# Causal multi-head attention and gated feed-forward layer with layer norms

A Trainium2 kernel in raw Bass, and a series of changes to it. Each change is traced through the code, then its result is given.

The kernel runs one transformer layer over four sequences of 1024 tokens. Each trip `n` of the inner loop handles two head pairs in sixteen steps: the tensor block forms scores, transposes probabilities and multiplies by values, the scalar block applies `Exp` and copies PSUM, the vector block takes row maxima and normalises, and the gpsimd block splits fp32 data into fp16 high and low parts. Projections and output transposes are spread over the steps as tasks that pass through `misc`, `stage` and a split. After four trips the tensor block projects `oT_hi` and `oT_lo` into `scores` in two halves, and layer norms, the feed-forward part and the store of `res` follow. Semaphores with counts computed from `seq`, `n` and the step order all of it, some of them seeded before the loop.

## The inputs

The reference program's inputs, by name, type and shape:

~~~text
L0_attn_x: float32 [4, 1024, 128]
L0_attn_wq: float32 [16, 64, 128]
L0_attn_wk: float32 [16, 64, 128]
L0_attn_wv: float32 [16, 64, 128]
L0_attn_wo: float32 [128, 1024]
L0_ffn_w_gate: int32 [384, 128]
L0_ffn_w_up: int32 [384, 128]
L0_ffn_w_down: int32 [128, 384]
~~~

## The kernel

This version passes the check below.

~~~python
import numpy as np
import concourse.bass as bass
import concourse.mybir as mybir
from concourse.alu_op_type import AluOpType as ALU
from contextlib import ExitStack
F32 = mybir.dt.float32
F16 = mybir.dt.float16
BF16 = mybir.dt.bfloat16
I32 = mybir.dt.int32
ACT = mybir.ActivationFunctionType
AX_X = mybir.AxisListType.X
P = 128
SEQS, SEQ, DIM = 4, 1024, 128
HEADS, HEAD = 16, 64
HID = 384
PAIRS = HEADS // 2
BLOCKS = SEQ // P
CH = 512
HB = HID // P
EPS = 1e-5
W_SCALE = 64.0
Q_EVAC = 1.0 / (W_SCALE * 8)
K_EVAC = 1.0 / W_SCALE
ATT_EPS = EPS * (W_SCALE * W_SCALE) ** 2
FFN_DIV = 127.0
def step_groups(i):
    blocks = [(h, t) for h in range(2) for t in range(i + 1)]
    return [blocks[c:c + 4] for c in range(0, len(blocks), 4)]
STEPS = 2 * BLOCKS
GROUPS = [(s, blk) for s in range(STEPS) for blk in step_groups(s % BLOCKS)]
NG = len(GROUPS)
STEP_GROUPS = [[g for g in range(NG) if GROUPS[g][0] == s] for s in range(STEPS)]
POOL_GROUPS = [g for g in range(NG) if g % 4 == 2]
LAG = 1
BODY_TASKS = [
    ("q", 0, 0), None, ("k", 0, 0), ("v", 0, 0), ("q", 0, 1), ("o", 0, 0), ("k", 0, 1), ("v", 0, 1),
    ("q", 1, 0), ("o", 0, 1), ("k", 1, 0), ("v", 1, 0), ("q", 1, 1), ("o", 1, 0), ("k", 1, 1), ("v", 1, 1),
    ("o", 1, 1),
]
TASK_NO = {t: n for n, t in enumerate([t for t in BODY_TASKS if t])}
BODY_TASK_COUNT = len(TASK_NO)
W_TASKS = 8 + 3
X_TASKS = SEQS * SEQ // CH
FIRST_TASKS = 6
PRE_TASKS = W_TASKS + X_TASKS + FIRST_TASKS
FFN_TASKS = 2
def build(nc, x, wq, wk, wv, wo, wg, wu, wd, out):
    ctx = ExitStack()
    def sb(name, shape, dt):
        return ctx.enter_context(nc.sbuf_tensor(name, shape, dt))
    def pb(name, shape, dt):
        return ctx.enter_context(nc.psum_tensor(name, shape, dt))
    def sem(name):
        return ctx.enter_context(nc.semaphore(name))
    with ctx:
        x_sb = sb("x_sb", [P, SEQS * BLOCKS, DIM], F32)
        xT_hi = sb("xT_hi", [P, SEQS * SEQ], F16)
        xT_lo = sb("xT_lo", [P, SEQS * SEQ], F16)
        f_int = sb("f_int", [P, 3, HB * P], I32)
        wT_hi = sb("wT_hi", [P, 4, PAIRS * P], F16)
        wT_lo = sb("wT_lo", [P, 4, PAIRS * P], F16)
        fT = sb("fT", [P, 3, HB * P], F16)
        ident = sb("ident", [P, P], F32)
        ident_bf = sb("ident_bf", [P, P], BF16)
        causal = sb("causal", [P, P], BF16)
        zeros = sb("zeros", [P, CH], F16)
        minus_half = sb("minus_half", [P, 8], F32)
        q_hi = sb("q_hi", [P, 2, SEQ], F16)
        q_lo = sb("q_lo", [P, 2, SEQ], F16)
        k_hi = sb("k_hi", [P, 2, SEQ], F16)
        k_lo = sb("k_lo", [P, 2, SEQ], F16)
        v_hi = sb("v_hi", [P, 2, SEQ], F16)
        v_lo = sb("v_lo", [P, 2, SEQ], F16)
        probs = sb("probs", [P, 2, 2, SEQ], F32)
        negmax = sb("negmax", [P, 4, 2], F32)
        rowsum = sb("rowsum", [P, 4, 2], F32)
        recip = sb("recip", [P, 4, 2], F32)
        pT_hi = sb("pT_hi", [P, 4, CH], F16)
        pT_lo = sb("pT_lo", [P, 4, CH], F16)
        pT_f = sb("pT_f", [P, 2, CH], F32)
        o_n = sb("o_n", [P, BLOCKS, P], F32)
        stage = sb("stage", [P, 2, CH], F32)
        oT_hi = sb("oT_hi", [P, PAIRS * SEQ], F16)
        oT_lo = sb("oT_lo", [P, PAIRS * SEQ], F16)
        w_raw = oT_hi[:, :].bitcast(F32).rearrange("p (w r d) -> p w r d", w=4, r=PAIRS)
        f_raw = oT_lo[:, 0:2 * 3 * HB * P].bitcast(F32).rearrange("p (w c) -> p w c", w=3)
        bst = sb("bst", [P, 8, 6], F32)
        mv = sb("mv", [P, 8, 2], F32)
        veps = sb("veps", [P, 8], F32)
        rstd = sb("rstd", [P, 8], F32)
        yn = sb("yn", [P, 8, DIM], F32)
        x1 = sb("x1", [P, 8, DIM], F32)
        x1n = sb("x1n", [P, 8, DIM], F32)
        x1T_hi = sb("x1T_hi", [P, SEQ], F16)
        x1T_lo = sb("x1T_lo", [P, SEQ], F16)
        e_f = sb("e_f", [P, 2, CH], F32)
        d_f = sb("d_f", [P, 2, CH], F32)
        r_f = sb("r_f", [P, 2, CH], F32)
        g_f = sb("g_f", [P, 2, CH], F32)
        h_f = sb("h_f", [P, 2, CH], F32)
        h_hi = sb("h_hi", [P, 2, HB, CH], F16)
        h_lo = sb("h_lo", [P, 2, HB, CH], F16)
        res = sb("res", [P, 8, DIM], F32)
        scores = pb("scores", [P, 2, SEQ], F32)
        pT = pb("pT", [P, 2, CH], F32)
        o_ps = pb("o_ps", [P, CH], F32)
        misc = pb("misc", [P, CH], F32)
        dma_w = sem("dma_w")
        dma_f = sem("dma_f")
        dma_x = [sem(f"dma_x{i}") for i in range(4)]
        dma_out = sem("dma_out")
        const_made = sem("const_made")
        const_ready = sem("const_ready")
        f_cast = sem("f_cast")
        ln_x_stats = sem("ln_x_stats")
        ln_x_aggr = sem("ln_x_aggr")
        ln_x_veps = sem("ln_x_veps")
        ln_x_rstd = sem("ln_x_rstd")
        ln_x_done = sem("ln_x_done")
        bank_filled = sem("bank_filled")
        staged = sem("staged")
        hi_split = sem("hi_split")
        split_done = sem("split_done")
        scores_ready = sem("scores_ready")
        max_ready = sem("max_ready")
        probs_ready = sem("probs_ready")
        pT_filled = sem("pT_filled")
        pT_copied = sem("pT_copied")
        lo_by_vector = sem("lo_by_vector")
        lo_by_pool = sem("lo_by_pool")
        pv_done = sem("pv_done")
        recip_ready = sem("recip_ready")
        o_ready = sem("o_ready")
        y_ready = sem("y_ready")
        st1, ag1, ve1, rs1, yn1_done, x1_done = [sem(n) for n in ("st1", "ag1", "ve1", "rs1", "yn1_done", "x1_done")]
        st2, ag2, ve2, rs2, x1n_done = [sem(n) for n in ("st2", "ag2", "ve2", "rs2", "x1n_done")]
        st3, ag3, ve3, rs3, yn3_done, res_done = [sem(n) for n in ("st3", "ag3", "ve3", "rs3", "yn3_done", "res_done")]
        gu_ready, e_ready, d_ready, r_ready, g_ready, h_ready, hh_ready, hl_ready, z_ready = [sem(n) for n in (
            "gu_ready", "e_ready", "d_ready", "r_ready", "g_ready", "h_ready", "hh_ready", "hl_ready", "z_ready")]
        held = sem("held")
        RING = 4
        def task_count(n, seq, t):
            return n * BODY_TASK_COUNT + seq * FFN_TASKS + (PRE_TASKS + t + 1)
        pool_before = [len([q for q in POOL_GROUPS if q < g]) for g in range(NG + 1)]
        vec_before = [g - pool_before[g] for g in range(NG + 1)]
        def hi_count(n, seq, pools, tasks):
            return n * (len(POOL_GROUPS) + BODY_TASK_COUNT) + seq * FFN_TASKS + (PRE_HI + pools + tasks)
        PRE_HI = PRE_TASKS - 3
        def group_lo_ready(eng, n, g, before=0):
            if g < 0:
                g += NG
                if g in POOL_GROUPS:
                    eng.wait_ge(lo_by_pool, n * len(POOL_GROUPS) + (pool_before[g + 1] - len(POOL_GROUPS)) + 2)
                else:
                    eng.wait_ge(lo_by_vector, n * (NG - len(POOL_GROUPS)) + (vec_before[g + 1] - vec_before[NG]) + 2)
            elif g in POOL_GROUPS:
                eng.wait_ge(lo_by_pool, n * len(POOL_GROUPS) + pool_before[g + 1] + 2)
            else:
                eng.wait_ge(lo_by_vector, n * (NG - len(POOL_GROUPS)) + vec_before[g + 1] + 2)
        def hold(eng, semaphore, count):
            eng.wait_ge(semaphore, count)
            eng.sem_inc(held, 1)
        block = ctx.enter_context(nc.Block())
        @block.sync
        def _(sp):
            xv = x.rearrange("b (k p) d -> p (b k) d", p=P)
            for i in range(4):
                sp.dma_start(x_sb[:, i * 8:(i + 1) * 8, :], xv[:, i * 8:(i + 1) * 8, :]).then_inc(dma_x[i], 16)
                if i == 0:
                    for w, src in enumerate((wq, wk, wv)):
                        sp.dma_start(w_raw[:, w, :, :],
                                     src.rearrange("(r a) e d -> (a e) r d", a=2)).then_inc(dma_w, 16)
                    sp.dma_start(w_raw[:, 3, :, :], wo.rearrange("d (r c) -> d r c", c=P)).then_inc(dma_w, 16)
                    sp.dma_start(f_int[:, 0, :].rearrange("p (r d) -> p r d", d=DIM),
                                 wg.rearrange("(r p) d -> p r d", p=P)).then_inc(dma_f, 16)
                    sp.dma_start(f_int[:, 1, :].rearrange("p (r d) -> p r d", d=DIM),
                                 wu.rearrange("(r p) d -> p r d", p=P)).then_inc(dma_f, 16)
                    sp.dma_start(f_int[:, 2, :], wd).then_inc(dma_f, 16)
            with sp.Fori(0, SEQS) as seq:
                sp.wait_ge(res_done, seq * 2 + 2)
                sp.dma_start(out[bass.ds(seq, 1), :, :].rearrange("b (k p) d -> p (b k) d", p=P),
                             res[:, :, :]).then_inc(dma_out, 16)
            sp.wait_ge(dma_out, 16 * SEQS)
        @block.tensor
        def _(pe):
            mm = nc.tensor.matmul
            def task(count, before, fill):
                if before is not None:
                    pe.wait_ge(staged, before)
                fill().then_inc(bank_filled, 1)
            def transposes(srcs):
                def fill():
                    for c, s in enumerate(srcs):
                        last = nc.tensor.transpose(misc[:, c * P:(c + 1) * P], s, ident[:, :])
                    return last
                return fill
            def proj(kind, pair, seq, half):
                col = pair * P
                def fill():
                    if kind != "v":
                        w = "qk".index(kind)
                        rhs = (xT_hi[:, bass.ds(seq * SEQ + half * CH, CH)], xT_lo[:, bass.ds(seq * SEQ + half * CH, CH)])
                        lhs = (wT_hi[:, w, bass.ds(col, P)], wT_lo[:, w, bass.ds(col, P)])
                        mm(misc[:, :], lhs[0], rhs[0], start=True, stop=False)
                        mm(misc[:, :], lhs[0], rhs[1], start=False, stop=False)
                        return mm(misc[:, :], lhs[1], rhs[0], start=False, stop=True)
                    for c in range(4):
                        o = misc[:, c * P:(c + 1) * P]
                        tok = bass.ds(seq * SEQ + half * CH + c * P, P)
                        mm(o, xT_hi[:, tok], wT_hi[:, 2, bass.ds(col, P)], start=True, stop=False)
                        mm(o, xT_hi[:, tok], wT_lo[:, 2, bass.ds(col, P)], start=False, stop=False)
                        last = mm(o, xT_lo[:, tok], wT_hi[:, 2, bass.ds(col, P)], start=False, stop=True)
                    return last
                return fill
            def step_scores(s):
                buf, i = (s // BLOCKS) % 2, s % BLOCKS
                keys = (i + 1) * P
                qs = slice(i * P, (i + 1) * P)
                for c0 in range(0, keys, CH):
                    c1 = min(c0 + CH, keys)
                    last_chunk = c1 == keys
                    for n, (a, b) in enumerate(((q_hi, k_hi), (q_hi, k_lo), (q_lo, k_hi))):
                        for h in range(2):
                            r = slice(h * HEAD, (h + 1) * HEAD)
                            last = mm(scores[:, h, c0:c1], a[r, buf, qs], b[r, buf, c0:c1], start=(n == 0),
                                      stop=(n == 2 and not last_chunk))
                    if last_chunk:
                        for h in range(2):
                            mm(scores[:, h, i * P:keys], ident_bf[:, :], causal[:, :], start=False,
                               stop=True).then_inc(scores_ready, 1)
            done = 0
            pe.wait_ge(const_ready, 1)
            pe.wait_ge(dma_w, 64)
            for w in range(4):
                for half in range(2):
                    task(None, done if done else None, transposes(
                        [w_raw[:, w, half * 4 + c, :] for c in range(4)]))
                    done += 1
            pe.wait_ge(f_cast, 3)
            for f in range(3):
                task(None, done, transposes([f_raw[:, f, c * P:(c + 1) * P] for c in range(HB)]))
                done += 1
            for g in range(X_TASKS):
                pe.wait_ge(ln_x_done, g + 1)
                task(None, done, transposes([x1n[:, (g % 2) * 4 + c, :] for c in range(4)]))
                done += 1
            pe.wait_ge(split_done, W_TASKS + X_TASKS)
            for kind, half in (("q", 0), ("k", 0), ("v", 0), ("q", 1), ("k", 1), ("v", 1)):
                task(None, done, proj(kind, 0, 0, half))
                done += 1
            pe.wait_ge(split_done, PRE_TASKS - 4)
            step_scores(0)
            pe.sem_inc(pv_done, RING)
            pe.sem_inc(lo_by_vector, 2)
            pe.sem_inc(lo_by_pool, 2)
            pe.sem_inc(pT_copied, 2)
            with pe.Fori(0, SEQS) as seq:
                with pe.Fori(0, SEQS) as j:
                    n = pe.snap(seq * 4 + j)
                    task_no = 0
                    def pv(g):
                        s, blocks = GROUPS[g]
                        buf, i = (s // BLOCKS) % 2, s % BLOCKS
                        group_lo_ready(pe, n, g)
                        if g == STEP_GROUPS[s][0]:
                            pe.wait_ge(o_ready, n * STEPS + s)
                        for c, (h, t) in enumerate(blocks):
                            o = o_ps[:, h * HEAD:(h + 1) * HEAD]
                            col = slice(c * P, (c + 1) * P)
                            vs = slice(t * P + h * HEAD, t * P + (h + 1) * HEAD)
                            mm(o, pT_hi[:, g % RING, col], v_hi[:, buf, vs], start=(t == 0), stop=False)
                            mm(o, pT_hi[:, g % RING, col], v_lo[:, buf, vs], start=False, stop=False)
                            last = mm(o, pT_lo[:, g % RING, col], v_hi[:, buf, vs], start=False, stop=(t == i))
                        last.then_inc(pv_done, 1)
                    for s in range(STEPS):
                        u, i = s // BLOCKS, s % BLOCKS
                        nxt = s + 1
                        if nxt % BLOCKS == 0:
                            pe.wait_ge(split_done, task_count(n, seq, TASK_NO[("k", u, 0)]))
                        if nxt % BLOCKS == 4:
                            if u == 0:
                                pe.wait_ge(split_done, task_count(n, seq, -1))
                            else:
                                pe.wait_ge(split_done, task_count(n, seq, TASK_NO[("k", 0, 1)]))
                        pe.wait_ge(probs_ready, n * 2 * STEPS + (2 * s + 2))
                        step_scores(nxt)
                        t = BODY_TASKS[s]
                        if t:
                            kind, uu, half = t
                            if kind == "o":
                                pe.wait_ge(o_ready, n * STEPS + (uu * BLOCKS + half * 4 + 4))
                                fill = transposes([o_n[:, half * 4 + c, :] for c in range(4)])
                            else:
                                gp = n * 2 + (u + 1)
                                fill = proj(kind, gp % PAIRS, (gp // PAIRS) % SEQS, half)
                            task(None, task_count(n, seq, task_no - 1), fill)
                            task_no += 1
                        if i == 0 and s == 0:
                            pe.wait_ge(split_done, task_count(n, seq, -1))
                        if i == 0 and s == BLOCKS:
                            pe.wait_ge(split_done, task_count(n, seq, TASK_NO[("v", 0, 1)]))
                        for g in STEP_GROUPS[s]:
                            if g % BLOCKS >= 0:
                                pe.wait_ge(probs_ready, n * 2 * STEPS + (2 * s + 1 + GROUPS[g][1][-1][0]))
                            prev = g - 2
                            if (prev % NG) in POOL_GROUPS:
                                pe.wait_ge(pT_copied, n * NG + (prev + 1 + 2))
                            else:
                                group_lo_ready(pe, n, prev)
                            for c, (h, t) in enumerate(GROUPS[g][1]):
                                last = nc.tensor.transpose(pT[:, g % 2, c * P:(c + 1) * P],
                                                           probs[:, s % 2, h, t * P:(t + 1) * P], ident[:, :])
                            last.then_inc(pT_filled, 1)
                            if g >= LAG:
                                pv(g - LAG)
                    for g in range(NG - LAG, NG):
                        pv(g)
                    pe.wait_ge(o_ready, n * STEPS + STEPS)
                    task(None, task_count(n, seq, task_no - 1), transposes([o_n[:, 4 + c, :] for c in range(4)]))
                    task_no += 1
                    assert task_no == BODY_TASK_COUNT
                nb = pe.snap(seq * 4 + 4)
                pe.wait_ge(split_done, nb * BODY_TASK_COUNT + seq * FFN_TASKS + PRE_TASKS)
                pe.wait_ge(probs_ready, nb * 2 * STEPS + 2)
                for half in range(2):
                    for c in range(4):
                        tok = half * CH + c * P
                        o = scores[:, 0, half * CH + c * P:half * CH + (c + 1) * P]
                        for r in range(PAIRS):
                            w = slice(r * P, (r + 1) * P)
                            a = slice(r * SEQ + tok, r * SEQ + tok + P)
                            mm(o, oT_hi[:, a], wT_hi[:, 3, w], start=(r == 0), stop=False)
                            mm(o, oT_hi[:, a], wT_lo[:, 3, w], start=False, stop=False)
                            last = mm(o, oT_lo[:, a], wT_hi[:, 3, w], start=False, stop=(r == PAIRS - 1))
                    last.then_inc(y_ready, 1)
                for half in range(2):
                    pe.wait_ge(x1n_done, seq * 2 + half + 1)
                    task(None, nb * BODY_TASK_COUNT + seq * FFN_TASKS + (PRE_TASKS + half),
                         transposes([x1n[:, half * 4 + c, :] for c in range(4)]))
                for c in range(2 * HB):
                    half, hb = c // HB, c % HB
                    bank = 1 - c % 2
                    if hb == 0:
                        pe.wait_ge(split_done, nb * BODY_TASK_COUNT + seq * FFN_TASKS + (PRE_TASKS + half + 1))
                    if c >= 2:
                        pe.wait_ge(h_ready, seq * 2 * HB + c - 1)
                    elif c == 1:
                        pe.wait_ge(yn1_done, seq * 2 + 2)
                    for m in range(2):
                        o = scores[:, bank, m * CH:(m + 1) * CH]
                        w = fT[:, m, hb * P:(hb + 1) * P]
                        mm(o, w, x1T_hi[:, half * CH:(half + 1) * CH], start=True, stop=False)
                        last = mm(o, w, x1T_lo[:, half * CH:(half + 1) * CH], start=False, stop=True)
                    last.then_inc(gu_ready, 1)
                for half in range(2):
                    pe.wait_ge(hl_ready, seq * 2 * HB + (half + 1) * HB)
                    for c in range(4):
                        o = pT[:, half, c * P:(c + 1) * P]
                        col = slice(c * P, (c + 1) * P)
                        for hb in range(HB):
                            w = fT[:, 2, hb * P:(hb + 1) * P]
                            mm(o, h_hi[:, half, hb, col], w, start=(hb == 0), stop=False)
                            last = mm(o, h_lo[:, half, hb, col], w, start=False, stop=(hb == HB - 1))
                    last.then_inc(z_ready, 1)
                pe.wait_ge(yn3_done, seq * 2 + 2)
        @block.scalar
        def _(act):
            def copy_task(count_filled, slot, cols, scale, free):
                act.wait_ge(bank_filled, count_filled)
                if free is not None:
                    act.wait_ge(split_done, free)
                nc.scalar.activation(stage[:, slot, 0:cols], misc[:, 0:cols], ACT.Copy, scale=scale).then_inc(staged, 1)
            def task_copy(n, seq, t, kind):
                scale = {"q": Q_EVAC, "k": K_EVAC, "v": 1.0, "o": 1.0}[kind]
                copy_task(task_count(n, seq, t), (PRE_TASKS + t) % 2, CH, scale, task_count(n, seq, t - 2))
            def exp(n, s, first=False):
                def head(h):
                    i = s % BLOCKS
                    keys = (i + 1) * P
                    if first:
                        act.wait_ge(max_ready, h + 1)
                    else:
                        act.wait_ge(max_ready, n * 2 * STEPS + (2 * s + h + 1))
                        if h == 0:
                            act.wait_ge(pT_filled, n * NG + (STEP_GROUPS[s - 2][-1] + 1 if s >= 2 else 0))
                    nc.scalar.activation(probs[:, s % 2, h, 0:keys], scores[:, h, 0:keys], ACT.Exp,
                                         bias=negmax[:, s % 4, h:h + 1],
                                         accum_out=rowsum[:, s % 4, h:h + 1]).then_inc(probs_ready, 1)
                return head
            done = 0
            for w in range(4):
                for half in range(2):
                    copy_task(done + 1, done % 2, CH, W_SCALE, done - 1 if done >= 2 else None)
                    done += 1
            for f in range(3):
                copy_task(done + 1, done % 2, HB * P, 1.0, done - 1)
                done += 1
            for g in range(X_TASKS):
                copy_task(done + 1, done % 2, CH, 1.0, done - 1)
                done += 1
            for kind, half in (("q", 0), ("k", 0), ("v", 0), ("q", 1), ("k", 1), ("v", 1)):
                scale = {"q": Q_EVAC, "k": K_EVAC, "v": 1.0}[kind]
                copy_task(done + 1, done % 2, CH, scale, done - 1)
                done += 1
            first = exp(None, 0, first=True)
            first(0)
            first(1)
            with act.Fori(0, SEQS) as seq:
                with act.Fori(0, SEQS) as j:
                    n = act.snap(seq * 4 + j)
                    task_no = 0
                    def group_copy(g):
                        cols = len(GROUPS[g][1]) * P
                        act.wait_ge(pT_filled, n * NG + (g + 1))
                        if g in POOL_GROUPS:
                            k = pool_before[g]
                            act.wait_ge(lo_by_pool, n * len(POOL_GROUPS) + (k + 1))
                            nc.scalar.copy(pT_f[:, k % 2, 0:cols], pT[:, g % 2, 0:cols]).then_inc(pT_copied, 1)
                        else:
                            act.wait_ge(pv_done, n * NG + (g + 1))
                            nc.scalar.copy(pT_hi[:, g % RING, 0:cols], pT[:, g % 2, 0:cols]).then_inc(pT_copied, 1)
                    for s in range(STEPS):
                        nxt = exp(n, s + 1)
                        gs = STEP_GROUPS[s]
                        group_copy(gs[0])
                        nxt(0)
                        for g in gs[1:3]:
                            group_copy(g)
                        nxt(1)
                        for g in gs[3:]:
                            group_copy(g)
                        if BODY_TASKS[s]:
                            task_copy(n, seq, task_no, BODY_TASKS[s][0])
                            task_no += 1
                    task_copy(n, seq, task_no, "o")
                    task_no += 1
                nb = act.snap(seq * 4 + 4)
                for half in range(2):
                    t = nb * BODY_TASK_COUNT + seq * FFN_TASKS + (PRE_TASKS + half)
                    copy_task(t + 1, (PRE_TASKS + half) % 2, CH, 1.0, t - 1)
                for c in range(2 * HB):
                    act.wait_ge(gu_ready, seq * 2 * HB + c + 1)
                    if c >= 2:
                        act.wait_ge(d_ready, seq * 2 * HB + c - 1)
                    nc.scalar.activation(e_f[:, c % 2, :], scores[:, 1 - c % 2, 0:CH], ACT.Exp,
                                         scale=-1.0 / FFN_DIV).then_inc(e_ready, 1)
        @block.vector
        def _(dve):
            tt, ts = nc.vector.tensor_tensor, nc.vector.tensor_scalar
            def row_max(n, s):
                def head(h):
                    keys = (s % BLOCKS + 1) * P
                    if n is None:
                        dve.wait_ge(scores_ready, h + 1)
                    else:
                        dve.wait_ge(scores_ready, n * 2 * STEPS + (2 * s + h + 1))
                    nc.vector.tensor_reduce(negmax[:, s % 4, h:h + 1], scores[:, h, 0:keys], AX_X, ALU.max,
                                            negate=True).then_inc(max_ready, 1)
                return head
            for g in range(X_TASKS):
                if g % 2 == 0:
                    dve.wait_ge(dma_x[g // 2], 16)
                for c in range(4):
                    last = nc.vector.bn_stats(bst[:, (g % 2) * 4 + c, :], x_sb[:, g * 4 + c, :])
                last.then_inc(ln_x_stats, 1)
                dve.wait_ge(ln_x_stats, g + 1)
                if g >= 2:
                    dve.wait_ge(ln_x_rstd, g - 1)
                for c in range(4):
                    last = nc.vector.bn_aggr(mv[:, (g % 2) * 4 + c, :], bst[:, (g % 2) * 4 + c, :])
                last.then_inc(ln_x_aggr, 1)
                dve.wait_ge(ln_x_rstd, g + 1)
                dve.wait_ge(ln_x_aggr, g + 1)
                if g >= 2:
                    dve.wait_ge(bank_filled, W_TASKS + g - 1)
                for c in range(4):
                    k = (g % 2) * 4 + c
                    last = ts(x1n[:, k, :], x_sb[:, g * 4 + c, :], mv[:, k, 0:1], rstd[:, k:k + 1],
                              ALU.subtract, ALU.mult)
                last.then_inc(ln_x_done, 1)
            row_max(None, 0)(0)
            row_max(None, 0)(1)
            with dve.Fori(0, SEQS) as seq:
                with dve.Fori(0, SEQS) as j:
                    n = dve.snap(seq * 4 + j)
                    def group_lo(g):
                        if g in POOL_GROUPS:
                            return
                        cols = len(GROUPS[g][1]) * P
                        dve.wait_ge(pT_copied, n * NG + (g + 1 + 2))
                        tt(pT_lo[:, g % RING, 0:cols], pT[:, g % 2, 0:cols], pT_hi[:, g % RING, 0:cols],
                           ALU.subtract).then_inc(lo_by_vector, 1)
                    def reciprocal(s):
                        dve.wait_ge(probs_ready, n * 2 * STEPS + (2 * s + 2))
                        nc.vector.reciprocal(recip[:, s % 4, :], rowsum[:, s % 4, :]).then_inc(recip_ready, 1)
                    def normalise(s):
                        dve.wait_ge(recip_ready, n * STEPS + (s + 1))
                        dve.wait_ge(pv_done, n * NG + (STEP_GROUPS[s][-1] + 1 + RING))
                        if s % 4 == 0:
                            u, half = s // BLOCKS, (s % BLOCKS) // 4
                            before = (0, half) if u == 1 else None
                            if before:
                                dve.wait_ge(bank_filled, task_count(n, seq, TASK_NO[("o",) + before]))
                            else:
                                dve.wait_ge(bank_filled, task_count(n, seq, -1))
                        tt(o_n[:, s % BLOCKS, :].rearrange("p (h e) -> p h e", h=2),
                           o_ps[:, 0:P].rearrange("p (h e) -> p h e", h=2),
                           recip[:, s % 4, :].unsqueeze(2).to_broadcast([P, 2, HEAD]), ALU.mult).then_inc(o_ready, 1)
                    for s in range(STEPS):
                        nxt = row_max(n, s + 1)
                        gs = STEP_GROUPS[s]
                        nxt(0)
                        if s:
                            reciprocal(s - 1)
                        group_lo(gs[0])
                        if s:
                            normalise(s - 1)
                        nxt(1)
                        for g in gs[1:]:
                            group_lo(g)
                    reciprocal(STEPS - 1)
                    normalise(STEPS - 1)
                def layernorm_stats(count, stats, aggr, k0, src, free=None):
                    for c in range(4):
                        last = nc.vector.bn_stats(bst[:, k0 + c, :], src(c))
                    last.then_inc(stats, 1)
                    hold(dve, stats, count)
                    for c in range(4):
                        last = nc.vector.bn_aggr(mv[:, k0 + c, :], bst[:, k0 + c, :])
                    last.then_inc(aggr, 1)
                def apply_norm(done, dst, k0, src):
                    for c in range(4):
                        k = k0 + c
                        last = ts(dst[:, k, :], src(c), mv[:, k, 0:1], rstd[:, k:k + 1], ALU.subtract, ALU.mult)
                    last.then_inc(done, 1)
                def y_block(half):
                    return lambda c: scores[:, 0, half * CH + c * P:half * CH + (c + 1) * P]
                for half in range(2):
                    dve.wait_ge(y_ready, seq * 2 + half + 1)
                    layernorm_stats(seq * 2 + half + 1, st1, ag1, half * 4, y_block(half))
                for half in range(2):
                    dve.wait_ge(rs1, seq * 2 + half + 1)
                    dve.wait_ge(ag1, seq * 2 + half + 1)
                    apply_norm(yn1_done, yn, half * 4, y_block(half))
                for half in range(2):
                    dve.wait_ge(x1_done, seq * 2 + half + 1)
                    layernorm_stats(seq * 2 + half + 1, st2, ag2, half * 4, lambda c: x1[:, half * 4 + c, :])
                for half in range(2):
                    dve.wait_ge(rs2, seq * 2 + half + 1)
                    dve.wait_ge(ag2, seq * 2 + half + 1)
                    apply_norm(x1n_done, x1n, half * 4, lambda c: x1[:, half * 4 + c, :])
                for c in range(2 * HB):
                    k = seq * 2 * HB + c + 1
                    bank = 1 - c % 2
                    dve.wait_ge(e_ready, k)
                    nc.vector.tensor_scalar_add(d_f[:, c % 2, :], e_f[:, c % 2, :], 1.0).then_inc(d_ready, 1)
                    dve.wait_ge(d_ready, k)
                    nc.vector.reciprocal(r_f[:, c % 2, :], d_f[:, c % 2, :]).then_inc(r_ready, 1)
                    dve.wait_ge(r_ready, k)
                    tt(g_f[:, c % 2, :], scores[:, bank, 0:CH], r_f[:, c % 2, :], ALU.mult).then_inc(g_ready, 1)
                    dve.wait_ge(g_ready, k)
                    if c >= 2:
                        dve.wait_ge(hl_ready, k - 2)
                    nc.vector.scalar_tensor_tensor(out=h_f[:, c % 2, :], in0=scores[:, bank, CH:2 * CH],
                                                   scalar=1.0 / (FFN_DIV * FFN_DIV), in1=g_f[:, c % 2, :],
                                                   op0=ALU.mult, op1=ALU.mult).then_inc(h_ready, 1)
                def z_block(half):
                    return lambda c: pT[:, half, c * P:(c + 1) * P]
                for half in range(2):
                    dve.wait_ge(z_ready, seq * 2 + half + 1)
                    layernorm_stats(seq * 2 + half + 1, st3, ag3, half * 4, z_block(half))
                for half in range(2):
                    dve.wait_ge(rs3, seq * 2 + half + 1)
                    dve.wait_ge(ag3, seq * 2 + half + 1)
                    apply_norm(yn3_done, yn, half * 4, z_block(half))
        @block.gpsimd
        def _(pool):
            gp = nc.gpsimd
            hi_done = [0]
            gp.memset(ident[:, :], 0.0)
            gp.memset(ident_bf[:, :], 0.0)
            gp.memset(causal[:, :], 0.0)
            gp.memset(zeros[:, :], 0.0)
            gp.memset(minus_half[:, :], -0.5).then_inc(const_made, 1)
            pool.wait_ge(const_made, 1)
            for m in (ident, ident_bf):
                gp.affine_select(out=m[:, :], in_=m[:, :], compare_op=ALU.not_equal, fill=1.0, base=0,
                                 pattern=[[-1, P]], channel_multiplier=1)
            gp.affine_select(out=causal[:, :], in_=causal[:, :], compare_op=ALU.is_ge, fill=-1e30, base=0,
                             pattern=[[-1, P]], channel_multiplier=1).then_inc(const_ready, 1)
            pool.wait_ge(dma_f, 48)
            for f in range(3):
                gp.tensor_copy(f_raw[:, f, :], f_int[:, f, :]).then_inc(f_cast, 1)
            def split(src, hi, lo, hi_count, moving=False):
                pool.sem_inc(held, 1)
                if moving:
                    gp.tensor_tensor(hi, src, zeros[:, :], ALU.add).then_inc(hi_split, 1)
                else:
                    gp.tensor_scalar(hi, src, 1.0, 0.0, ALU.mult, ALU.add).then_inc(hi_split, 1)
                pool.wait_ge(hi_split, hi_count)
                return gp.tensor_tensor(lo, src, hi, ALU.subtract)
            def make_rstd(count, aggr, veps_sem, rs_sem, k0, eps):
                hold(pool, aggr, count)
                gp.tensor_scalar(veps[:, k0:k0 + 4], mv[:, k0:k0 + 4, 1], eps, None, ALU.add).then_inc(veps_sem, 1)
                pool.wait_ge(veps_sem, count)
                gp.tensor_tensor(rstd[:, k0:k0 + 4], veps[:, k0:k0 + 4], minus_half[:, 0:4],
                                 ALU.pow).then_inc(rs_sem, 1)
            done = 0
            for w in range(4):
                for half in range(2):
                    pool.wait_ge(staged, done + 1)
                    dst = slice(half * CH, (half + 1) * CH)
                    split(stage[:, done % 2, :], wT_hi[:, w, dst], wT_lo[:, w, dst], done + 1).then_inc(split_done, 1)
                    done += 1
            hi_done = done
            for f in range(3):
                pool.wait_ge(staged, done + 1)
                gp.tensor_scalar(fT[:, f, :], stage[:, done % 2, 0:HB * P], 1.0, 0.0, ALU.mult,
                                 ALU.add).then_inc(split_done, 1)
                done += 1
            for g in range(X_TASKS + 1):
                if g < X_TASKS:
                    make_rstd(g + 1, ln_x_aggr, ln_x_veps, ln_x_rstd, (g % 2) * 4, EPS)
                if g >= 1:
                    pool.wait_ge(staged, done + 1)
                    dst = slice((g - 1) * CH, g * CH)
                    hi_done += 1
                    split(stage[:, done % 2, :], xT_hi[:, dst], xT_lo[:, dst], hi_done).then_inc(split_done, 1)
                    done += 1
            for kind, half in (("q", 0), ("k", 0), ("v", 0), ("q", 1), ("k", 1), ("v", 1)):
                pool.wait_ge(staged, done + 1)
                hi, lo = {"q": (q_hi, q_lo), "k": (k_hi, k_lo), "v": (v_hi, v_lo)}[kind]
                dst = slice(half * CH, (half + 1) * CH)
                hi_done += 1
                split(stage[:, done % 2, :], hi[:, 0, dst], lo[:, 0, dst], hi_done).then_inc(split_done, 1)
                done += 1
            assert done == PRE_TASKS and hi_done == PRE_HI
            with pool.Fori(0, SEQS) as seq:
                with pool.Fori(0, SEQS) as j:
                    n = pool.snap(seq * 4 + j)
                    task_no = 0
                    pools = 0
                    def split_task(t, pools):
                        kind, uu, half = [b for b in BODY_TASKS if b][t]
                        pool.wait_ge(staged, task_count(n, seq, t))
                        src = stage[:, (PRE_TASKS + t) % 2, :]
                        if kind == "o":
                            if uu == 0:
                                pool.wait_ge(y_ready, seq * 2)
                            dst = bass.ds(j * 2 * SEQ + (uu * SEQ + half * CH), CH)
                            hi, lo = oT_hi[:, dst], oT_lo[:, dst]
                        else:
                            a, b = {"q": (q_hi, q_lo), "k": (k_hi, k_lo), "v": (v_hi, v_lo)}[kind]
                            dst = slice(half * CH, (half + 1) * CH)
                            hi, lo = a[:, 1 - uu, dst], b[:, 1 - uu, dst]
                            if half == 0:
                                if kind == "v":
                                    pool.wait_ge(pv_done, n * NG + (NG // 2 * uu + RING))
                                else:
                                    pool.wait_ge(scores_ready, n * 2 * STEPS + (2 * BLOCKS * uu))
                        split(src, hi, lo, hi_count(n, seq, pools, t + 1), kind == "o").then_inc(split_done, 1)
                    for s in range(STEPS):
                        for g in STEP_GROUPS[s]:
                            if g in POOL_GROUPS:
                                cols = len(GROUPS[g][1]) * P
                                pool.wait_ge(pT_copied, n * NG + (g + 1 + 2))
                                pool.wait_ge(pv_done, n * NG + (g + 1))
                                pools += 1
                                split(pT_f[:, (pools - 1) % 2, 0:cols], pT_hi[:, g % RING, 0:cols],
                                      pT_lo[:, g % RING, 0:cols],
                                      hi_count(n, seq, pools, task_no)).then_inc(lo_by_pool, 1)
                        if BODY_TASKS[s]:
                            split_task(task_no, pools)
                            task_no += 1
                    split_task(task_no, pools)
                    task_no += 1
                nb = pool.snap(seq * 4 + 4)
                for half in range(2):
                    make_rstd(seq * 2 + half + 1, ag1, ve1, rs1, half * 4, ATT_EPS)
                for half in range(2):
                    pool.wait_ge(yn1_done, seq * 2 + half + 1)
                    gp.tensor_tensor(x1[:, half * 4:half * 4 + 4, :],
                                     x_sb[:, bass.ds(seq * 8 + half * 4, 4), :],
                                     yn[:, half * 4:half * 4 + 4, :], ALU.add).then_inc(x1_done, 1)
                for half in range(2):
                    make_rstd(seq * 2 + half + 1, ag2, ve2, rs2, half * 4, EPS)
                for half in range(2):
                    pool.wait_ge(staged, nb * BODY_TASK_COUNT + seq * FFN_TASKS + (PRE_TASKS + half + 1))
                    dst = slice(half * CH, (half + 1) * CH)
                    split(stage[:, (PRE_TASKS + half) % 2, :], x1T_hi[:, dst], x1T_lo[:, dst],
                          hi_count(nb, seq, 0, half + 1)).then_inc(split_done, 1)
                for c in range(2 * HB):
                    half, hb = c // HB, c % HB
                    k = seq * 2 * HB + c + 1
                    hold(pool, h_ready, k)
                    gp.tensor_scalar(h_hi[:, half, hb, :], h_f[:, c % 2, :], 1.0, 0.0, ALU.mult,
                                     ALU.add).then_inc(hh_ready, 1)
                    pool.wait_ge(hh_ready, k)
                    gp.tensor_tensor(h_lo[:, half, hb, :], h_f[:, c % 2, :], h_hi[:, half, hb, :],
                                     ALU.subtract).then_inc(hl_ready, 1)
                for half in range(2):
                    make_rstd(seq * 2 + half + 1, ag3, ve3, rs3, half * 4, EPS * FFN_DIV * FFN_DIV)
                for half in range(2):
                    pool.wait_ge(yn3_done, seq * 2 + half + 1)
                    pool.wait_ge(dma_out, seq * 16)
                    gp.tensor_tensor(res[:, half * 4:half * 4 + 4, :], x1[:, half * 4:half * 4 + 4, :],
                                     yn[:, half * 4:half * 4 + 4, :], ALU.add).then_inc(res_done, 1)
_INS = ["L0_attn_x", "L0_attn_wq", "L0_attn_wk", "L0_attn_wv", "L0_attn_wo",
        "L0_ffn_w_gate", "L0_ffn_w_up", "L0_ffn_w_down"]
def kernel(**inputs):
    import concourse.bacc as _bacc
    from concourse.bass_utils import run_bass_kernel_spmd as _run
    nc = _bacc.Bacc("TRN2", target_bir_lowering=False, num_devices=1)
    arrays, args = {}, []
    for name in _INS:
        a = np.ascontiguousarray(inputs[name])
        arrays[f"in_{name}"] = a
        args.append(nc.dram_tensor(f"in_{name}", a.shape, mybir.dt.from_np(a.dtype), kind="ExternalInput").ap())
    out = nc.dram_tensor("out_0", (SEQS, SEQ, DIM), F32, kind="ExternalOutput").ap()
    build(nc, *args, out)
    r = _run(nc, [arrays], core_ids=[0])
    return r.results[0]["out_0"]
~~~

## The check

Each version is built for the chip and then run in the instruction-level simulator with its race detector on. The run must end, and the outputs must be finite and agree with the reference within bounds. A version can fail by a data race (a PSUM bank conflict among them), a semaphore race, a deadlock, NaN or inf, wrong values, a read of memory that it has not written, or a refusal by the build. The simulator fills memory that was never written with NaN and refuses most reads of bytes that still belong to an earlier tile.

## Change 1, to the kernel above

~~~diff
--- before.py
+++ after.py
@@ -164,6 +164,7 @@
         @block.sync
         def _(sp):
             xv = x.rearrange("b (k p) d -> p (b k) d", p=P)
+            sp.sem_inc(dma_out, 16)
             for i in range(4):
                 sp.dma_start(x_sb[:, i * 8:(i + 1) * 8, :], xv[:, i * 8:(i + 1) * 8, :]).then_inc(dma_x[i], 16)
                 if i == 0:
@@ -180,7 +181,7 @@
                 sp.wait_ge(res_done, seq * 2 + 2)
                 sp.dma_start(out[bass.ds(seq, 1), :, :].rearrange("b (k p) d -> p (b k) d", p=P),
                              res[:, :, :]).then_inc(dma_out, 16)
-            sp.wait_ge(dma_out, 16 * SEQS)
+            sp.wait_ge(dma_out, 16 * (SEQS + 1))
         @block.tensor
         def _(pe):
             mm = nc.tensor.matmul
@@ -254,6 +255,9 @@
             pe.sem_inc(lo_by_vector, 2)
             pe.sem_inc(lo_by_pool, 2)
             pe.sem_inc(pT_copied, 2)
+            pe.sem_inc(o_ready, 1)
+            pe.sem_inc(pT_filled, 1)
+            pe.sem_inc(y_ready, 1)
             with pe.Fori(0, SEQS) as seq:
                 with pe.Fori(0, SEQS) as j:
                     n = pe.snap(seq * 4 + j)
@@ -263,7 +267,7 @@
                         buf, i = (s // BLOCKS) % 2, s % BLOCKS
                         group_lo_ready(pe, n, g)
                         if g == STEP_GROUPS[s][0]:
-                            pe.wait_ge(o_ready, n * STEPS + s)
+                            pe.wait_ge(o_ready, n * STEPS + (s + 1))
                         for c, (h, t) in enumerate(blocks):
                             o = o_ps[:, h * HEAD:(h + 1) * HEAD]
                             col = slice(c * P, (c + 1) * P)
@@ -288,7 +292,7 @@
                         if t:
                             kind, uu, half = t
                             if kind == "o":
-                                pe.wait_ge(o_ready, n * STEPS + (uu * BLOCKS + half * 4 + 4))
+                                pe.wait_ge(o_ready, n * STEPS + (uu * BLOCKS + half * 4 + 4 + 1))
                                 fill = transposes([o_n[:, half * 4 + c, :] for c in range(4)])
                             else:
                                 gp = n * 2 + (u + 1)
@@ -315,7 +319,7 @@
                                 pv(g - LAG)
                     for g in range(NG - LAG, NG):
                         pv(g)
-                    pe.wait_ge(o_ready, n * STEPS + STEPS)
+                    pe.wait_ge(o_ready, n * STEPS + (STEPS + 1))
                     task(None, task_count(n, seq, task_no - 1), transposes([o_n[:, 4 + c, :] for c in range(4)]))
                     task_no += 1
                     assert task_no == BODY_TASK_COUNT
@@ -382,7 +386,7 @@
                     else:
                         act.wait_ge(max_ready, n * 2 * STEPS + (2 * s + h + 1))
                         if h == 0:
-                            act.wait_ge(pT_filled, n * NG + (STEP_GROUPS[s - 2][-1] + 1 if s >= 2 else 0))
+                            act.wait_ge(pT_filled, n * NG + (STEP_GROUPS[s - 2][-1] + 1 + 1 if s >= 2 else 1))
                     nc.scalar.activation(probs[:, s % 2, h, 0:keys], scores[:, h, 0:keys], ACT.Exp,
                                          bias=negmax[:, s % 4, h:h + 1],
                                          accum_out=rowsum[:, s % 4, h:h + 1]).then_inc(probs_ready, 1)
@@ -411,7 +415,7 @@
                     task_no = 0
                     def group_copy(g):
                         cols = len(GROUPS[g][1]) * P
-                        act.wait_ge(pT_filled, n * NG + (g + 1))
+                        act.wait_ge(pT_filled, n * NG + (g + 1 + 1))
                         if g in POOL_GROUPS:
                             k = pool_before[g]
                             act.wait_ge(lo_by_pool, n * len(POOL_GROUPS) + (k + 1))
@@ -536,7 +540,7 @@
                 def y_block(half):
                     return lambda c: scores[:, 0, half * CH + c * P:half * CH + (c + 1) * P]
                 for half in range(2):
-                    dve.wait_ge(y_ready, seq * 2 + half + 1)
+                    dve.wait_ge(y_ready, seq * 2 + (half + 1 + 1))
                     layernorm_stats(seq * 2 + half + 1, st1, ag1, half * 4, y_block(half))
                 for half in range(2):
                     dve.wait_ge(rs1, seq * 2 + half + 1)
@@ -657,7 +661,7 @@
                                 if kind == "v":
                                     pool.wait_ge(pv_done, n * NG + (NG // 2 * uu + RING))
                                 else:
-                                    pool.wait_ge(scores_ready, n * 2 * STEPS + (2 * BLOCKS * uu))
+                                    pool.wait_ge(scores_ready, n * 2 * STEPS + (2 * BLOCKS * uu + 1))
                         split(src, hi, lo, hi_count(n, seq, pools, t + 1), kind == "o").then_inc(split_done, 1)
                     for s in range(STEPS):
                         for g in STEP_GROUPS[s]:
@@ -702,7 +706,7 @@
                     make_rstd(seq * 2 + half + 1, ag3, ve3, rs3, half * 4, EPS * FFN_DIV * FFN_DIV)
                 for half in range(2):
                     pool.wait_ge(yn3_done, seq * 2 + half + 1)
-                    pool.wait_ge(dma_out, seq * 16)
+                    pool.wait_ge(dma_out, seq * 16 + 16)
                     gp.tensor_tensor(res[:, half * 4:half * 4 + 4, :], x1[:, half * 4:half * 4 + 4, :],
                                      yn[:, half * 4:half * 4 + 4, :], ALU.add).then_inc(res_done, 1)
 _INS = ["L0_attn_x", "L0_attn_wq", "L0_attn_wk", "L0_attn_wv", "L0_attn_wo",
~~~

The change seeds `dma_out` by 16 and `o_ready`, `pT_filled` and `y_ready` by 1, raises most waits on them to match, and raises a `scores_ready` wait by 1. Two things are to be checked: whether the unchanged `y_ready` wait in `split_task` still leaves `oT_hi` and `oT_lo` read before they are rewritten, and whether `scores_ready` reaches its raised count without depending on the waiting split.

`last.then_inc(y_ready, 1)` runs once per projected half. With the seed, `seq * 2` is reached after only the first half of sequence `seq - 1`. The gpsimd block, though, has already run that sequence's `make_rstd` on `ag1`, whose second `hold` needs `2 * seq`. The vector block adds that count behind `dve.wait_ge(y_ready, seq * 2 + (half + 1 + 1))` for half 1, which needs both halves. The Trainium skill's TensorE page has matmuls complete in program order, so every read of `oT_hi` and `oT_lo` is finished before a later split. In sequence 0 nothing has been projected.

Each `step_scores` call adds 2 to `scores_ready`, and body `n` starts at `32n + 2`. For `uu` 0 the raised count is `32n + 1`, already there. For `uu` 1 it is `32n + 17`, and `step_scores(8)`, issued at step 7, brings `32n + 18`. That call waits for the `("k", 0, 0)` split, while the `("q", 1, 0)` fill comes at step 8. The count does not depend on the waiting split.

Verdict: it passes the check.

Result: the version passed the check.

## Change 2, on top of change 1

~~~diff
--- before.py
+++ after.py
@@ -650,7 +650,7 @@
                         src = stage[:, (PRE_TASKS + t) % 2, :]
                         if kind == "o":
                             if uu == 0:
-                                pool.wait_ge(y_ready, seq * 2)
+                                pool.wait_ge(y_ready, seq * 2 + 1)
                             dst = bass.ds(j * 2 * SEQ + (uu * SEQ + half * CH), CH)
                             hi, lo = oT_hi[:, dst], oT_lo[:, dst]
                         else:
~~~

The change raises by one the `y_ready` count for which `split_task` waits before it writes the `o` tasks of a body's first head pair. Two things are to be checked: whether `y_ready` reaches `seq * 2 + 1` before that wait in every sequence, the first included, and whether the output-projection matmuls of the previous sequence have read `oT_hi` and `oT_lo` before the splits overwrite them.

`pe.sem_inc(y_ready, 1)` runs once before the tensor block's loop, and `last.then_inc(y_ready, 1)` runs twice per sequence. When the projections of sequences 0 to `seq - 1` are done the count is `1 + 2 * seq`, the number now awaited. In sequence 0 the seed alone gives 1. The tensor block reaches it after pre-loop waits on splits that the gpsimd block finishes before its own loop. In later sequences the gpsimd block has already run the previous sequence's `make_rstd` on `ag1`, which the vector block adds only after both projected halves, so the count is there.

Each projected half reads all eight pairs of `oT_hi` and `oT_lo` in `range(PAIRS)` and puts its increment on its last matmul. The Trainium skill's TensorE page states that matmuls complete in program order, so `seq * 2 + 1` means that both halves of every earlier sequence have been read. The wait stands before the `("o", 0, 0)` split, the first `o` split of a body, and the other three follow it in the gpsimd program. Old data is read before it is overwritten.

Verdict: it passes the check.

Result: the version passed the check.

## Change 3, on top of change 2

~~~diff
--- before.py
+++ after.py
@@ -181,7 +181,7 @@
                 sp.wait_ge(res_done, seq * 2 + 2)
                 sp.dma_start(out[bass.ds(seq, 1), :, :].rearrange("b (k p) d -> p (b k) d", p=P),
                              res[:, :, :]).then_inc(dma_out, 16)
-            sp.wait_ge(dma_out, 16 * (SEQS + 1))
+            sp.wait_ge(dma_out, 16 * SEQS)
         @block.tensor
         def _(pe):
             mm = nc.tensor.matmul
~~~

The change lowers the sync block's final wait on `dma_out` from `16 * (SEQS + 1)` to `16 * SEQS`, keeping the initial increment of 16. Two things are to be checked: whether the gpsimd wait at `seq * 16 + 16` holds each write of `res` until the previous store has read it, and whether the final wait covers the last store to `out` before the kernel ends.

The sync block adds 16 and then issues four stores of 16 each, so `dma_out` ends at 80. Before writing `res` in sequence `seq`, the gpsimd block waits for `seq * 16 + 16`, which is the seed plus `seq` complete stores. Store `seq` is issued only after `sp.wait_ge(res_done, seq * 2 + 2)`, so no two stores are in flight together and the count is exact. The Trainium skill's DMA page says that the full 16 means all data has landed. Each earlier store has therefore read `res` before it is rewritten.

The final wait asks for 64, which is 16 plus three stores. In sequence 3 the gpsimd wait is itself at 64, and it stands ahead of the two `res_done` increments that let the fourth store go. When that store is issued, `dma_out` is already at 64, so `sp.wait_ge(dma_out, 16 * SEQS)` passes at once. The fourth store's increments up to 80 are covered by neither wait, and the program can end while the last sequence of `out` is still being written.

Verdict: it fails with a semaphore race.

Result: the version failed with a semaphore race.

~~~text
SemaphoreRace: The program ends on core 0 but no engine of the core is ordered after these semaphore increments. Wait for each on core 0 before the program ends (a plain Pool drain also waits for Pool's own DMAs):
  semaphore $106 dma_out: SP (I-78) (incremented it to 80)
~~~

## Change 4, on top of change 2

~~~diff
--- before.py
+++ after.py
@@ -164,7 +164,6 @@
         @block.sync
         def _(sp):
             xv = x.rearrange("b (k p) d -> p (b k) d", p=P)
-            sp.sem_inc(dma_out, 16)
             for i in range(4):
                 sp.dma_start(x_sb[:, i * 8:(i + 1) * 8, :], xv[:, i * 8:(i + 1) * 8, :]).then_inc(dma_x[i], 16)
                 if i == 0:
~~~

The change removes the initial increment of `dma_out` by 16 and leaves every wait on that semaphore as it was. Two things are to be checked: whether the gpsimd wait for `seq * 16 + 16` can be met in each sequence before the store that itself waits on `res_done`, and whether the stores alone bring `dma_out` to the final count of `16 * (SEQS + 1)`.

In sequence 0 the gpsimd block reaches `pool.wait_ge(dma_out, seq * 16 + 16)`, which asks for 16 before the first write of `res`. Without the seed, `dma_out` is 0, and its only increments are `.then_inc(dma_out, 16)` on the stores. The first store stands behind `sp.wait_ge(res_done, seq * 2 + 2)`, which asks for 2.

`res_done` is added by the `gp.tensor_tensor(res[...])` that follows the gpsimd wait, once per half. So the gpsimd block needs 16 on `dma_out` from a store, the store needs 2 on `res_done`, and both of those increments lie behind the gpsimd wait. Neither count leaves 0 and the circle is closed. The other engines then stop as well, because sequence 1 needs gpsimd splits such as those counted by `lo_by_pool`.

The final count is a second fault. Four stores of 16 make 64, and `sp.wait_ge(dma_out, 16 * (SEQS + 1))` asks for 80. It is never reached, since the first store is not issued.

Verdict: it deadlocks.

Result: the version deadlocked.

~~~text
DeadlockException: Deadlock detected!
simulate(): machine quiescent with 8 timeline(s) still parked — deadlock:
  Core 0: SP waits for PL, PL waits for SP.
  The program has branches, so an instruction said to be still to come may never run.
  Core 0: SP is stuck at I-4077 (FusedRegOps, just before kernel.py:181): res_done (Sem146) is 0 and must be >= 2. PL I-4054 (TensorTensor, kernel.py:709) would add 1, but PL is stuck at it; 1 more instruction would add to it.
  Core 0: PL is stuck at I-4054 (TensorTensor, kernel.py:709): dma_out (Sem106) is 0 and must be >= 16. SP I-77 (DMACopy, kernel.py:181) would add 16, but comes 1 instruction after I-4077, where SP is stuck.
[cut]
~~~

## Change 5, on top of change 2

~~~diff
--- before.py
+++ after.py
@@ -292,7 +292,7 @@
                         if t:
                             kind, uu, half = t
                             if kind == "o":
-                                pe.wait_ge(o_ready, n * STEPS + (uu * BLOCKS + half * 4 + 4 + 1))
+                                pe.wait_ge(o_ready, n * STEPS + (uu * BLOCKS + half * 4 + 4))
                                 fill = transposes([o_n[:, half * 4 + c, :] for c in range(4)])
                             else:
                                 gp = n * 2 + (u + 1)
~~~

The change lowers by one the `o_ready` count for which the tensor block waits before the in-loop `o` transposes, keeping the seed of 1. Two things are to be checked: whether the fourth `normalise` of the half is ordered before the transposes at `("o", 0, 1)`, where step 8 has one group, and whether `pv` waits order it at `("o", 0, 0)` and `("o", 1, 0)`.

With the seed, `o_ready` is 1 plus the finished `normalise` calls. At `("o", 0, 1)`, step 9, the lowered wait is `16n + 8`, seven calls of this body, so `normalise(7)` is missing. Step 8 has only group 20, and `pv(20)` runs behind the transposes. Ahead of them stands `pe.wait_ge(probs_ready, n * 2 * STEPS + (2 * s + 2))`, which at step 9 needs that step's head 1 `Exp`. That `Exp` waits for `max_ready` at `32n + 20`, added by `nxt(1)` in the vector block's step 8, after `normalise(s - 1)`, which is `normalise(7)`. The Trainium skill's PSUM page gives VectorE a strict FIFO queue, so the fourth call is ordered first.

`("o", 0, 0)` at step 5 needs steps 0 to 3. In step 4, with `g` at 7, `pv(6)` waits for `16n + 5`, which is the seed and four calls. `("o", 1, 0)` at step 13 needs steps 8 to 11. In step 12, with `g` at 27, `pv(26)` waits for `16n + 13`, twelve calls.

Verdict: it passes the check.

Result: the version passed the check.

## Change 6, on top of change 2

~~~diff
--- before.py
+++ after.py
@@ -540,7 +540,7 @@
                 def y_block(half):
                     return lambda c: scores[:, 0, half * CH + c * P:half * CH + (c + 1) * P]
                 for half in range(2):
-                    dve.wait_ge(y_ready, seq * 2 + (half + 1 + 1))
+                    dve.wait_ge(y_ready, seq * 2 + half + 1)
                     layernorm_stats(seq * 2 + half + 1, st1, ag1, half * 4, y_block(half))
                 for half in range(2):
                     dve.wait_ge(rs1, seq * 2 + half + 1)
~~~

The change lowers the vector block's wait on `y_ready` by one, to `seq * 2 + half + 1`, while the tensor block still seeds that semaphore by 1. Two things are to be checked: whether `bn_stats` reads each half of `scores` only after that half's projection matmuls finish, and whether the vector and tensor blocks never access the same `scores` bank at the same time.

In sequence 0, half 0, the lowered wait asks for 1, which `pe.sem_inc(y_ready, 1)` gave before the loop. After `normalise(STEPS - 1)` the vector block goes straight to `bn_stats`. The tensor block still has the last `o` transposes to do and must wait on `split_done` for the scalar copy and gpsimd split behind them before it projects.

The first `bn_stats` reads `scores[:, 0, 0:128]`. That range still holds what `step_scores(16)` wrote at step 15: the next body's first diagonal block, to which the `ident_bf` matmul added `causal`. Row p carries about -1e30 in every column above p. The Trainium skill's VectorE page gives fp32 arithmetic, and a variance statistic squares this to about 1e60, beyond fp32, so `bst` receives values that are not finite.

The second place fails too. Half 1 asks for 2, the seed plus half 0, so `bn_stats` reads `scores[:, 0, 512:1024]` while matmuls write that bank. Half 0 comes earlier in the vector program, so its fault is met first.

Verdict: it produces NaN or inf.

Result: the version produced NaN or inf.

~~~text
NonfiniteError: bst has 253 nonfinite elements, 32.94270833333333%
~~~
